# A change to a kernel

A Trainium2 kernel in Tile for eight cores. Each change is traced through the code before it is run; then its result is given, and at the end why.

## The inputs

From the reference program:

~~~python
kernel_name = 'mk_adj_ffn_d2_adj_256_ce8814'
~~~

The reference program's inputs, by name, type and shape, before any split over the cores:

~~~text
x: bfloat16 [2708, 256]
adj: bfloat16 [2708, 2708]
L0_gnn_weight: bfloat16 [256, 256]
L0_gnn_weight_u: bfloat16 [4, 64, 1]
L0_gnn_weight_v: bfloat16 [4, 64, 1]
L0_gnn_bias: bfloat16 [1, 256]
L0_gnn_proj_w: bfloat16 [256, 256]
L0_gnn_proj_b: bfloat16 [256]
L0_ffn_gate_w: bfloat16 [256, 16]
L0_ffn_gate_b: bfloat16 [16]
L0_ffn_w1: bfloat16 [16, 256, 512]
L0_ffn_b1: bfloat16 [16, 512]
L0_ffn_w2: bfloat16 [16, 512, 256]
L0_ffn_b2: bfloat16 [16, 256]
L0_ffn_gamma: bfloat16 [256]
L0_ffn_beta: bfloat16 [256]
L1_gnn_Wqkv: bfloat16 [256, 768]
L1_gnn_bqkv: bfloat16 [768]
L1_gnn_Wout: bfloat16 [256, 256]
L1_gnn_bout: bfloat16 [256]
L1_gnn_graph_bias: bfloat16 [1, 1, 1]
L1_ffn_ln_w: bfloat16 [256]
L1_ffn_ln_b: bfloat16 [256]
L1_ffn_W: bfloat16 [256, 256]
L1_ffn_b: bfloat16 [256]
~~~

## The kernel

This version passes the check below. Parts that the changes do not touch are left out, as marked.

~~~python
import contextlib
import math
import concourse.bass as bass
from concourse import mybir
from concourse.masks import make_identity
BF = mybir.dt.bfloat16
F16 = mybir.dt.float16
F32 = mybir.dt.float32
I32 = mybir.dt.int32
ALU = mybir.AluOpType
ACT = mybir.ActivationFunctionType
AX = mybir.AxisListType
GROUPS = [list(range(8))]
N = 2708
D = 256
BASE = 338
CH = 114
NK = 3
T = CH * NK
TP = 344
NT = 8 * NK
NN = 22
NF = 2688
H = 4
E = 16
EPS = 1e-5
ITERS = 30
LIMIT = 0
def input_shard_spec():
    return {}
def kernel(tc, ins, outs):
    nc = tc.nc
    out = outs[0]
    V, A, G, PE, SP = nc.vector, nc.scalar, nc.gpsimd, nc.tensor, nc.sync
    with contextlib.ExitStack() as es_, contextlib.ExitStack() as moe_stack, contextlib.ExitStack() as a_stack:
        cp = es_.enter_context(tc.sbuf_pool(name="const", bufs=1))
        wp = es_.enter_context(tc.sbuf_pool(name="work", bufs=2))
        mp = moe_stack.enter_context(tc.sbuf_pool(name="moe", bufs=1))
        apool = a_stack.enter_context(tc.sbuf_pool(name="front", bufs=1))
        def cst(shape, dtype, name):
            return cp.tile(shape, dtype, name=name)
        def front(shape, dtype, name):
            return apool.tile(shape, dtype, name=name)
        pid = SP.partition_id()
        x, adj = ins["x"], ins["adj"]
        W = front([128, 2, D], BF, "W")
        A.dma_start(out=W[:], in_=ins["L0_gnn_weight"][:].rearrange("(k p) d -> p k d", p=128))
# ... lines 48 to 52 left out
        A.dma_start(out=x_own[:], in_=x[bass.ds(A.partition_id() * BASE, T), :].rearrange("(k p) c -> p k c", p=CH))
        xT = front([128, 2, 2720], BF, "xT")
        xTe = front([128, 2, 16], BF, "xTe")
        SP.dma_start_transpose(out=xT[:, :, 0:1024], in_=x[0:1024, :])
        adjN = front([128, NN, 352], BF, "adjN")
        adjNe = front([128, NN - 1, 16], BF, "adjNe")
        SP.dma_start_transpose(out=adjN[:, 0:8, 0:336], in_=adj[bass.ds(pid * BASE, 336), 0:1024])
        SP.dma_start_transpose(out=adjNe[:], in_=adj[bass.ds(pid * BASE + T - 16, 16), 0:NF])
        SP.dma_start_transpose(out=xT[:, :, 1024:2704], in_=x[1024:2704, :])
        SP.dma_start_transpose(out=xTe[:], in_=x[2692:2708, :])
        SP.dma_start_transpose(out=adjN[:, 8:NN - 1, 0:336], in_=adj[bass.ds(pid * BASE, 336), 1024:NF])
        pT = front([128, 2, D], BF, "pT")
        SP.dma_start_transpose(out=pT[:], in_=ins["L0_gnn_proj_w"][:])
        fT = front([128, 2, D], BF, "fT")
        SP.dma_start_transpose(out=fT[:], in_=ins["L1_ffn_W"][:])
# ... lines 68 to 70 left out
        w1 = mp.tile([128, E, 2, 512], BF, name="w1")
# ... lines 72 to 74 left out
        SP.dma_start(out=wqkv[:], in_=ins["L1_gnn_Wqkv"][:].rearrange("(k p) d -> p k d", p=128))
        wout = cst([128, 2, D], BF, "wout")
        SP.dma_start(out=wout[:], in_=ins["L1_gnn_Wout"][:].rearrange("(k p) d -> p k d", p=128))
# ... lines 78 to 104 left out
        neghalf = cst([128, 1], F32, "neghalf")
# ... lines 106 to 116 left out
        G.dma_start(out=vecs[0:64, :], in_=ins["L0_ffn_b1"][:].rearrange("e (k p) -> (e k) p", p=128))
        G.dma_start(out=vecs[64:70, :], in_=ins["L1_gnn_bqkv"][:].rearrange("(k p) -> k p", p=128))
        G.dma_start(out=vecs[70:72, :], in_=ins["L1_ffn_ln_w"][:].rearrange("(k p) -> k p", p=128))
        G.dma_start(out=vecs[72:74, :], in_=ins["L1_ffn_ln_b"][:].rearrange("(k p) -> k p", p=128))
# ... lines 121 to 124 left out
        rows = cst([1, 4, D], BF, "rows")
        G.dma_start(out=rows[:, 0, :], in_=ins["L1_gnn_bout"][:].unsqueeze(0))
        G.dma_start(out=rows[:, 1, :], in_=ins["L1_ffn_b"][:].unsqueeze(0))
        G.dma_start(out=rows[:, 2, :], in_=ins["L1_gnn_bqkv"][512:768].unsqueeze(0))
        G.dma_start(out=rows[:, 3, 0:E], in_=ins["L0_ffn_gate_b"][:].unsqueeze(0))
        gb_in = cst([128, 1], BF, "gb_in")
        G.dma_start(out=gb_in[:], in_=ins["L1_gnn_graph_bias"][0, :, :].to_broadcast([128, 1]))
        gw = cst([128, 2, E], BF, "gw")
        G.dma_start(out=gw[:], in_=ins["L0_ffn_gate_w"][:].rearrange("(k p) e -> p k e", p=128))
        b2 = cst([E, D], BF, "b2")
        G.dma_start(out=b2[:], in_=ins["L0_ffn_b2"][:])
# ... lines 136 to 142 left out
        hot = mp.tile([E, E, 128], F16, name="hot")
# ... lines 144 to 147 left out
        with tc.psum_pool(name="ps0", bufs=1) as pp:
            def misc(shape, dtype=F32):
                return pp.tile(shape, dtype, name="misc", tag="misc", bufs=1)
            def center(src, dst_of):
                n = src.shape[2]
                for kc in range(2):
                    m = pp.tile([128, 512], F32, name="cen", tag="at", bufs=2)
                    for k2 in range(2):
                        lhs = cenf if src.dtype == F32 else cenm
                        PE.matmul(m[:, 0:n], lhsT=lhs[:, int(k2 != kc), :], rhs=src[:, k2, :],
                                  start=k2 == 0, stop=k2 == 1)
                    A.copy(dst_of(kc), m[:, 0:n])
            for n in range(18):
                wm = pp.tile([128, 512], F32, name="wm", tag="sp", bufs=2)
# ... lines 162 to 174 left out
            def squares(eng, a, b):
                eng.tensor_tensor(x2T[:, :, a:b], xT[:, :, a:b], xT[:, :, a:b], op=ALU.mult)
            def log_var(s, p, n, tag):
                m2 = wp.tile([p, n], F32, name="m2" + tag, tag="m2" + tag, bufs=1)
                V.tensor_tensor(m2[:], s[:, :, 8], s[:, :, 8], op=ALU.mult)
                vv = wp.tile([p, n], F32, name="vv" + tag, tag="vv" + tag, bufs=1)
                V.scalar_tensor_tensor(vv[:], s[:, :, 9], 1.0 / D, m2[:], op0=ALU.mult, op1=ALU.subtract)
                V.tensor_scalar(vv[:], vv[:], 0.0, None, op0=ALU.max)
                lv = wp.tile([p, n], F32, name="lv" + tag, tag="lv" + tag, bufs=1)
                A.activation(lv[:], vv[:], ACT.Ln, bias=epst[0:p])
                return lv
            def stats(a, b):
                sp_ = pp.tile([128, b - a, 16], F32, name="stp", tag="misc", bufs=1)
                for t in range(a, b):
                    p = min(128, N - t * 128)
                    for kc in range(2):
                        PE.matmul(sp_[0:p, t - a, 0:9], lhsT=xT[:, kc, t * 128:t * 128 + p], rhs=Wf[:, kc, 256:265],
                                  start=kc == 0, stop=kc == 1)
                    for kc in range(2):
                        PE.matmul(sp_[0:p, t - a, 9:10], lhsT=x2T[:, kc, t * 128:t * 128 + p], rhs=ones[:, 0:1],
                                  start=kc == 0, stop=kc == 1)
                return sp_
            def keep_stats(a, b, sp_):
                if b == NN:
                    V.tensor_copy(st[:, a:b - 1, :], sp_[:, 0:b - 1 - a, 0:10])
                    V.tensor_copy(st[0:20, b - 1, :], sp_[0:20, b - 1 - a, 0:10])
                else:
                    V.tensor_copy(st[:, a:b, :], sp_[:, :, 0:10])
            def support(t):
                p = min(128, N - t * 128)
                sp_ = pp.tile([128, D], F32, name="sp", tag="sp", bufs=2)
                for kc in range(2):
                    PE.matmul(sp_[0:p, :], lhsT=xT[:, kc, t * 128:t * 128 + p], rhs=Wf[:, kc, 0:D],
                              start=kc == 0, stop=kc == 1)
                A.copy(s_sb[0:p, t, :, 0:64], sp_[0:p, :].rearrange("p (h o) -> p h o", o=64))
            def factors(a, b, tag, lv):
                n = b - a
                rs = wp.tile([128, n], F32, name="rs" + tag, tag="rs" + tag, bufs=1)
                A.activation(rs[:], lv[:], ACT.Exp, scale=-0.5)
                rb = rs[:].unsqueeze(2).to_broadcast([128, n, 4])
                V.tensor_tensor(F1[:, a:b], st[:, a:b, 0:4], rb, op=ALU.mult)
                A.activation(q1[:, a:b], F1[:, a:b], ACT.Exp, scale=0.8)
                A.activation(s_sb[:, a:b, :, 64], F1[:, a:b], ACT.Exp, scale=0.2)
                V.tensor_tensor(C1[:, a:b], s_sb[:, a:b, :, 64], rb, op=ALU.mult)
            def scale_support(a, b):
                for t in range(a, b):
                    p = min(128, N - t * 128)
                    G.tensor_tensor(s_sb[0:p, t, :, 0:64], s_sb[0:p, t, :, 0:64],
                                    C1[0:p, t, :].unsqueeze(2).to_broadcast([p, H, 64]), op=ALU.mult)
            e_of = {}
            def spread(t):
                p = min(128, N - t * 128)
                e_ = wp.tile([128, H, TP], BF, name="e0", tag="big", bufs=3)
                for h in reversed(range(H)):
                    V.tensor_scalar(e_[0:p, h, :], r_bc[0:p, h, :], q1[0:p, t, h:h + 1], None, op0=ALU.max)
                e_of[t] = e_
            def attend(t, ahead=True):
                p = min(128, N - t * 128)
                if t not in e_of:
# ... lines 234 to 248 left out
            SPLIT = 8
# ... lines 250 to 252 left out
            for kc in range(2):
                tp = pp.tile([128, NK, CH], BF, name="tpx", tag="at", bufs=2)
# ... lines 255 to 258 left out
            fo = pp.tile([CH, NK, 16], F32, name="fo", tag="at", bufs=2)
# ... lines 260 to 274 left out
            if True:
                for k in range(NK):
                    dg = wp.tile([CH, H, CH], BF, name="dg", tag="dg", bufs=3)
                    V.tensor_tensor(dg[:], ident[0:CH, 0:CH].unsqueeze(1).to_broadcast([CH, H, CH]),
                                    rr[:, k, :].unsqueeze(2).to_broadcast([CH, H, CH]), op=ALU.mult)
                    rp = pp.tile([128, H, CH], F32, name="rp", tag="at", bufs=2)
# ... lines 281 to 291 left out
            for k in range(NK):
                a = pp.tile([128, H, 65], F32, name="acc%d" % k, tag="acc%d" % k)
# ... lines 294 to 311 left out
            def adj_t(t):
                c0 = BASE * (t // NK) + CH * (t % NK)
                at = pp.tile([CH, NK, CH], BF, name="at", tag="at", bufs=2)
                for k in range(NK):
                    PE.transpose(at[:, k, :], adj_sb[:, k, c0:c0 + CH], ident[0:CH, 0:CH])
                A.copy(adjT[:, t, :], at[:].rearrange("p k q -> p (k q)"))
# ... lines 318 to 334 left out
            at = pp.tile([20, NK, CH], BF, name="atl", tag="at", bufs=2)
# ... lines 336 to 359 left out
            rec = wp.tile([CH, NK, H], F32, name="rec", tag="rec", bufs=1)
# ... lines 361 to 367 left out
        def taker(pool, tags=None, **kw):
            def take(shape, dtype, name):
                if tags is None:
                    return pool.tile(shape, dtype, name=name, tag=name, **kw)
                tag, bufs = tags[name if name in tags else None]
                return pool.tile(shape, dtype, name=name, tag=tag, bufs=bufs)
            return take
        def row_stats(src, tag):
            p = src.shape[0]
            s6 = wp.tile([p, 6], F32, name="s6" + tag, tag="s6", bufs=4)
            mv = wp.tile([p, 2], F32, name="mv" + tag, tag="mv", bufs=4)
            V.bn_stats(out=s6[:], in_=src)
            V.bn_aggr(out=mv[:], in_=s6[:])
            lv = wp.tile([p, 1], F32, name="lv" + tag, tag="lvc", bufs=4)
            A.activation(lv[:], mv[:, 1:2], ACT.Ln, bias=epst[0:p])
            rs = wp.tile([p, 1], F32, name="rs" + tag, tag="rsc", bufs=4)
            A.activation(rs[:], lv[:], ACT.Exp, scale=-0.5)
            return mv[:, 0:1], rs[:]
        def layernorm_chunk(src, dst, tag):
            mean, rs = row_stats(src, tag)
            V.tensor_scalar(dst, src, mean, rs, op0=ALU.subtract, op1=ALU.mult)
        def chunk_T(pool, src, dst, k, copy):
            tp = pool([128, 2, CH], F16, "rt")
            for kc in range(2):
                PE.transpose(tp[:, kc, :], src[:, kc * 128:(kc + 1) * 128], id16[0:CH, 0:CH])
            copy(dst[:, :, k * CH:(k + 1) * CH], tp[:])
# ... lines 394 to 396 left out
        w2 = mp2.tile([128, E, 4, D], BF, name="w2")
        for e in range(0, E, 2):
            SP.dma_start(out=w2[:, e:e + 2], in_=ins["L0_ffn_w2"][e:e + 2].rearrange("e (k p) d -> p e k d", p=128))
        xn1 = mp2.tile([CH, NK, D], F16, name="xn1")
        x2 = mid.tile([CH, NK, D], F32, name="x2")
        x2h = mid.tile([CH, 2, NK, D], BF, name="x2h")
        xb2 = mid.tile([CH, NK, D], F16, name="xb2")
        xT2 = mid.tile([128, 2, T], F16, name="xT2")
        k_own = mid.tile([128, 2 * T], F16, name="k_own")
        xnT = mp2.tile([128, 2, T], F16, name="xnT")
        gT = mp2.tile([E, T], F16, name="gT")
        xb = mp2.tile([CH, NK, D], F32, name="xb")
        KW, VW = 2 * T, NK * H * 65
        qT = mid.tile([128, H, T], F16, name="qT")
        v_own = mid.tile([128, VW], F16, name="v_own")
        x4 = mid.tile([128, NK, D], BF, name="x4")
        H2 = [[mid.tile([128, 2, 128], F16, name="h2_%d_%d" % (k, b)) for b in range(2)] for k in range(NK)]
        def moe_prepare(alloc):
            gn = wp.tile([CH, NK, E], F16, name="gn", tag="gn", bufs=1)
            gtp = alloc([E, NK, CH], F16, "gtp")
            for k in range(NK):
# ... lines 418 to 423 left out
                ls = wp.tile([CH, E], F32, name="ls", tag="ls", bufs=3)
                V.tensor_copy(ls[:], lg[:])
                m8 = wp.tile([CH, 8], F32, name="m8", tag="m8", bufs=3)
                V.max(out=m8[:], in_=ls[:])
                nm = wp.tile([CH, 1], F32, name="nm", tag="nm", bufs=3)
                V.tensor_scalar(nm[:], m8[:, 0:1], -1.0, None, op0=ALU.mult)
                ge = wp.tile([CH, E], F32, name="ge", tag="ge", bufs=3)
                A.activation(ge[:], ls[:], ACT.Exp, bias=nm[:])
                gm = wp.tile([CH, E], F32, name="gm", tag="gm", bufs=3)
                gs = wp.tile([CH, 1], F32, name="gs", tag="gs", bufs=3)
# ... lines 434 to 440 left out
        def experts(pp, accm, beside):
            hms = {}
            for n in range(E + 1):
                if n < E:
                    hs = wp.tile([128, 4, T], BF, name="hs", tag="big", bufs=3)
                    hms[n] = wp.tile([128, 4, T], BF, name="hm", tag="bigm", bufs=3)
                    for f in range(4):
                        hp = pp.tile([128, T], F32, name="hp", tag="hp", bufs=4)
# ... lines 449 to 452 left out
                    gp = pp.tile([128, T], F32, name="gp", tag="gp", bufs=1)
                    PE.matmul(gp[:], lhsT=hot[:, n, :], rhs=gT[:], start=True, stop=True)
                    g_bc = wp.tile([128, T], BF, name="g_bc", tag="g_bc", bufs=3)
# ... lines 456 to 466 left out
        def residual(accm):
            for k in range(NK):
                PE.matmul(accm[k][:], lhsT=gT[:, k * CH:(k + 1) * CH], rhs=b2[:], start=True, stop=False,
                          skip_group_check=True)
                PE.matmul(accm[k][:], lhsT=id16[0:CH, 0:CH], rhs=xn1[:, k, :], start=False, stop=False,
                          skip_group_check=True)
        def experts_loop(take, accm):
            residual(accm)
            g_bc = wp.tile([128, T], BF, name="g_bcl", tag="g_bc", bufs=3)
            hs = wp.tile([128, 4, T], BF, name="hsl", tag="big", bufs=3)
            hm = wp.tile([128, 4, T], BF, name="hml", tag="bigm", bufs=3)
# ... lines 478 to 497 left out
        def count_ok(src, limit, n, name):
            p, m = src.shape
            sq = wp.tile([p, m], F32, name="sq" + name, tag="sq", bufs=1)
            V.tensor_tensor(sq[:], src, src, op=ALU.mult)
            V.tensor_scalar(sq[:], sq[:], limit * limit, None, op0=ALU.is_le)
            c = wp.tile([p, 1], F32, name="c" + name, tag="okc", bufs=2)
            V.tensor_reduce(c[:], sq[:], op=ALU.add, axis=AX.X)
            V.tensor_scalar(violations[0:p, n:n + 1], c[:], m - 0.5, None, op0=ALU.is_lt)
# ... lines 506 to 508 left out
        flags = cst([1, 2], I32, "flags")
        V.memset(violations[:], 0.0)
        V.memset(onesf[:], 1.0)
        def check(e, pp):
            if e < 8:
                vb = wp.tile([CH, 3 * T], BF, name="vb", tag="vb", bufs=1)
# ... lines 515 to 527 left out
            elif e == 13:
                raise_flag(0, bad[:, 1:2], pp.tile([128, T], F32, name="gp", tag="gp", bufs=1)[0:1, 0:1])
        def raise_flag(n, src, psum):
            PE.matmul(psum, lhsT=src, rhs=onesf[0:src.shape[0], :], start=True, stop=True)
            V.tensor_scalar(flags[:, n:n + 1], psum, 0.5, None, op0=ALU.is_gt)
        def general_layer0(take):
            with tc.sbuf_pool(name="gen0", bufs=1) as gp_:
                Wg = gp_.tile([128, 2, D], BF, name="Wg")
                SP.dma_start(out=Wg[:], in_=ins["L0_gnn_weight"][:].rearrange("(k p) d -> p k d", p=128))
                ag = gp_.tile([CH, N], BF, name="ag")
                f1d = nc.dram_tensor("f1d", [H, NN * 128], F32)
                for h in range(H):
                    SP.dma_start(out=f1d[h, :].rearrange("(t p) -> p t", p=128), in_=F1[:, :, h])
                sg = gp_.tile([128, NN, H, 65], BF, name="sg")
                V.memset(sg[:], 1.0)
                w = gp_.tile([CH, N], F32, name="wg")
                eg = gp_.tile([CH, N], BF, name="eg")
                eT = gp_.tile([128, NN, CH], BF, name="eT")
                mx = gp_.tile([CH, 1], F32, name="mxg")
                rg = gp_.tile([CH, 1], F32, name="rg")
                def supports(t, row, p):
                    xt = gp_.tile([128, D], BF, name="xt", tag="xt", bufs=2)
                    SP.dma_start(out=xt[0:p, :], in_=row)
                    mean, rs = row_stats(xt[0:p, :], "g")
                    xn = gp_.tile([128, D], F16, name="xng", tag="xng", bufs=2)
                    V.tensor_scalar(xn[0:p, :], xt[0:p, :], mean, rs, op0=ALU.subtract, op1=ALU.mult)
                    xr = gp_.tile([128, 2, 128], F16, name="xr", tag="xr", bufs=2)
# ... lines 555 to 600 left out
        accm = [pa.tile([CH, D], F32, name="accm%d" % k, tag="accm%d" % k) for k in range(NK)]
        with tc.psum_pool(name="ps3", bufs=1) as pp:
# ... lines 603 to 612 left out
            ET = mybir.EngineType
# ... lines 614 to 620 left out
        pp = stages.enter_context(tc.psum_pool(name="ps4", bufs=2))
        ordered = contextlib.ExitStack()
        ordered.enter_context(tc.manual_schedule(engines={ET.PE, ET.Activation, ET.DVE}))
        sb, sc_, kps = {}, {}, {}
        def spread_of(k, src, tag):
            s6 = wp.tile([CH, 6], F32, name="s6" + tag, tag="s6", bufs=4)
            mv = wp.tile([CH, 2], F32, name="mv" + tag, tag="mv_" + tag, bufs=3)
            V.bn_stats(out=s6[:], in_=src)
            V.bn_aggr(out=mv[:], in_=s6[:])
            return mv
        def rstd_of(mv, tag):
            lv = wp.tile([CH, 1], F32, name="lv" + tag, tag="lvc", bufs=4)
            A.activation(lv[:], mv[:, 1:2], ACT.Ln, bias=epst[0:CH])
            rs = wp.tile([CH, 1], F32, name="rs" + tag, tag="rs_" + tag, bufs=3)
            A.activation(rs[:], lv[:], ACT.Exp, scale=-0.5)
            return rs
        def after_experts(k):
            mv = spread_of(k, accm[k][:], "b")
            sb[k] = (mv, rstd_of(mv, "b"))
        def second_residual(k):
            mv, rs = sb[k]
            yn = wp.tile([CH, D], F32, name="yn", tag="big", bufs=3)
            V.scalar_tensor_tensor(yn[:], accm[k][:], mv[:, 0:1], bcd[:, 2, :], op0=ALU.subtract, op1=ALU.mult)
            V.scalar_tensor_tensor(x2[:, k, :], yn[:], rs[:], xb[:, k, :], op0=ALU.mult, op1=ALU.add)
            mv = spread_of(k, x2[:, k, :], "c")
            sc_[k] = (mv, rstd_of(mv, "c"))
        def normalize(k):
            mv, rs = sc_[k]
            nm = wp.tile([CH, 1], F32, name="nmc", tag="nmc", bufs=3)
            V.scalar_tensor_tensor(nm[:], mv[:, 0:1], -1.0, rs[:], op0=ALU.mult, op1=ALU.mult)
            A.activation(xb2[:, k, :], x2[:, k, :], ACT.Identity, scale=rs[:], bias=nm[:])
        def keys(k):
            chunk_T(taker(pp, bufs=1), xb2[:, k, :], xT2, k, A.copy)
            kps[k] = pp.tile([128, 2, CH], F32, name="kp", tag="kp")
            for m in range(2):
                for kc in range(2):
                    PE.matmul(kps[k][:, m, :], lhsT=wqkv[:, kc, (2 + m) * 128:(3 + m) * 128],
                              rhs=xT2[:, kc, k * CH:(k + 1) * CH], start=kc == 0, stop=kc == 1)
        def keep_keys(k):
            V.tensor_tensor(k_own[:].rearrange("p (m i) -> p m i", m=2)[:, :, k * CH:(k + 1) * CH], kps[k][:],
                            vt[:, 66:68].unsqueeze(2).to_broadcast([128, 2, CH]), op=ALU.add)
# ... lines 662 to 678 left out
        moe_stack.close()
        lp = es_.enter_context(tc.sbuf_pool(name="late", bufs=1))
        def cst(shape, dtype, name):
            return lp.tile(shape, dtype, name=name)
# ... lines 683 to 688 left out
        with tc.collective(replica_groups=GROUPS, shared_outs=[kall[:], vall[:]], sems=2) as cc:
            k_recv, v_recv = cc.sems
            cc.remote_dma_broadcast_einops(kall[:, :, 0:KW], k_own[:], remote_sem=k_recv, repeat="R p f -> S p R f")
            for k in range(NK):
                vp = pp.tile([CH, H, 64], F32, name="vp", tag="vp", bufs=2)
                vf = vp[:].rearrange("p h o -> p (h o)")
                for kc in range(2):
                    PE.matmul(vf, lhsT=xT2[:, kc, k * CH:(k + 1) * CH], rhs=wqkv[:, kc, 512:768],
                              start=kc == 0, stop=False)
                PE.matmul(vf, lhsT=ones[0:1, 0:CH], rhs=rows[:, 2, :], start=False, stop=True)
                o0 = k * H * 65
                V.tensor_copy(v_own[0:CH, o0:o0 + H * 65].rearrange("p (h o) -> p h o", o=65)[:, :, 0:64], vp[:])
            cc.remote_dma_broadcast_einops(vall[:], v_own[:], remote_sem=v_recv, repeat="R p f -> S p R f")
            for m in range(2):
                qp = pp.tile([128, T], F32, name="qp", tag="kp")
# ... lines 704 to 706 left out
                for n in range(2):
                    p0 = n * 64
                    A.activation(qT[p0:p0 + 64, 2 * m + n, :], qp[p0:p0 + 64, :], ACT.Identity,
                                 bias=vt[p0:p0 + 64, 64 + m:65 + m])
            ordered.close()
            cc.wait_inc(k_recv, 16, acquire=[kall[:]])
            cc.wait_inc(v_recv, 16, acquire=[vall[:]])
        stages.close()
        x3 = cst([CH, NK, D], F32, "x3")
        with tc.psum_pool(name="ps5", bufs=2) as pp:
            banks = []
            for k in range(2):
                a = pp.tile([128, 6, 65], F32, name="bank%d" % k, tag="bank%d" % k, bufs=1)
                PE.matmul(a[:].rearrange("p a b -> p (a b)"), lhsT=zeros[0:CH, 0:128], rhs=zeros[0:CH, 0:390],
                          start=True, stop=False, skip_group_check=True)
                banks.append(a)
            def acc1(k, h):
                return banks[(k * H + h) // 6][:, (k * H + h) % 6, :]
            units = [(t, h) for t in range(NT) for h in range(H)]
            groups = [units[n:n + 3] for n in range(0, len(units), 3)]
            ready = {}
            def scores(gi):
                grp = groups[gi]
                sp_ = pp.tile([128, 3, 512], F32, name="s1", tag="s1")
                for n, (t, h) in enumerate(grp):
                    r, k = divmod(t, NK)
                    c0 = (h // 2) * T + k * CH
                    PE.matmul(sp_[:, n, 0:T], lhsT=kall[:, r, c0:c0 + 128], rhs=qT[:, h, :], start=True, stop=True)
                es = wp.tile([CH, 3, T], BF, name="es", tag="big", bufs=3)
                A.activation(es[:], sp_[0:CH, :, 0:T], ACT.Exp, scale=0.125)
                em = em1[gi % 3]
                ev = em[:, 0:3 * T].rearrange("p (n i) -> p n i", i=T)
                n = 0
                while n < 3:
                    m = n
                    while m < 3 and grp[m][0] == grp[n][0]:
                        m += 1
                    V.tensor_tensor(ev[:, n:m, :], es[:, n:m, :],
                                    adjT[:, grp[n][0], :].unsqueeze(1).to_broadcast([CH, m - n, T]), op=ALU.mult)
                    n = m
                ready[gi] = em
            def values(gi):
                em = ready.pop(gi)
                for n, (t, h) in enumerate(groups[gi]):
                    r, kt = divmod(t, NK)
                    o0 = kt * H * 65 + h * 65
                    for k in range(NK):
                        c0 = n * T + k * CH
                        PE.matmul(acc1(k, h), lhsT=em[:, c0:c0 + 128], rhs=vall[0:CH, r, o0:o0 + 65],
                                  start=False, stop=t == NT - 1, skip_group_check=True)
            ET = mybir.EngineType
            with tc.manual_schedule(engines={ET.PE, ET.Activation, ET.DVE}):
# ... lines 759 to 764 left out
            o1 = cst([CH, NK, D], F16, "o1")
            rec = wp.tile([CH, NK * H], F32, name="rec1", tag="rec1", bufs=1)
            for b in range(2):
                V.reciprocal(rec[:, b * 6:b * 6 + 6], banks[b][0:CH, :, 64])
            o1f = o1[:].rearrange("p k (h o) -> p (k h) o", o=64)
            for b in range(2):
                V.tensor_tensor(o1f[:, b * 6:b * 6 + 6, :], banks[b][0:CH, :, 0:64],
                                rec[:, b * 6:b * 6 + 6].unsqueeze(2).to_broadcast([CH, 6, 64]), op=ALU.mult)
            tc.keep_in_program_order(A.preload_act_table_set("silu_and_others"))
        xn3 = cst([CH, NK, D], F16, "xn3")
        s6d = cst([CH, NK, 6], F32, "s6d")
        mvd = cst([CH, NK, 2], F32, "mvd")
        oT = cst([128, 2, T], F16, "oT")
        rsd = cst([CH, NK], F32, "rsd")
        vd = cst([CH, NK], F32, "vd")
        def project_out(pp):
            for k in range(NK):
                chunk_T(taker(pp, bufs=2), o1[:, k, :], oT, k, A.copy)
                op_ = pp.tile([CH, D], F32, name="op", tag="op", bufs=3)
                PE.matmul(op_[:], lhsT=ones[0:1, 0:CH], rhs=rows[:, 0, :], start=True, stop=False)
                for n in range(2):
                    PE.matmul(op_[:], lhsT=ident[0:CH, 0:CH], rhs=x2h[:, n, k, :], start=False, stop=False)
                for kc in range(2):
                    PE.matmul(op_[:], lhsT=oT[:, kc, k * CH:(k + 1) * CH], rhs=wout[:, kc, :],
                              start=False, stop=kc == 1)
                V.bn_stats(out=s6d[:, k, :], in_=op_[:])
                A.copy(x3[:, k, :], op_[:])
                V.bn_aggr(out=mvd[:, k, :], in_=s6d[:, k, :])
                V.tensor_scalar(vd[:, k:k + 1], mvd[:, k, 1:2], EPS, None, op0=ALU.add)
                G.tensor_tensor(rsd[:, k:k + 1], vd[:, k:k + 1], neghalf[0:CH], op=ALU.pow)
                V.tensor_scalar(xn3[:, k, :], x3[:, k, :], mvd[:, k, 0:1], rsd[:, k:k + 1],
                                op0=ALU.subtract, op1=ALU.mult)
        def general_layer1(pp):
            with tc.sbuf_pool(name="gen1", bufs=1) as gp_:
                am = gp_.tile([CH, 8, T], BF, name="am")
                keep = gp_.tile([CH, 8, T], BF, name="keep")
                V.memset(keep[:], 1.0)
                euler = gp_.tile([CH, 8], F32, name="euler")
                V.memset(euler[:], math.e)
                V.memset(keep[:, 1:8, 0:4], 0.0)
                m01 = gp_.tile([CH, 8, T], BF, name="m01b")
                gbm = gp_.tile([CH, 8, T], F32, name="gbm")
                low = gp_.tile([CH, 8, T], F32, name="low")
                sc = gp_.tile([CH, 8, T], F32, name="scg")
                pg = gp_.tile([CH, 8, T], BF, name="pg")
                pT_ = gp_.tile([CH, NT, CH], BF, name="pTg")
                mx = gp_.tile([CH, 1], F32, name="mxh")
                rg = gp_.tile([CH, 1], F32, name="rgh")
                with tc.For_i(0, NK, 1) as k:
                    for r in range(8):
                        SP.dma_start(out=am[:, r, :], in_=adj[bass.ds(pid * BASE + k * CH, CH), r * BASE:r * BASE + T])
                    V.tensor_scalar(m01[:], am[:], 0.0, None, op0=ALU.not_equal)
                    V.tensor_scalar(gbm[:], am[:], gb_bc[0:CH], None, op0=ALU.mult)
                    V.tensor_scalar(low[:], m01[:], -1.0, 1e9, op0=ALU.add, op1=ALU.mult)
                    with tc.For_i(0, H // 2, 1) as h2:
                        for hl in range(2):
                            for r in range(8):
                                ps = pp.tile([CH, T], F32, name="scp", tag="scp", bufs=1)
                                PE.matmul(ps[:], lhsT=qT[:].rearrange("p h i -> p (h i)")
                                          [:, bass.ds(h2 * 2 * T + k * CH + hl * T, CH)],
                                          rhs=kall[:, r, bass.ds(h2 * T, T)], start=True, stop=True)
                                V.scalar_tensor_tensor(sc[:, r, :], ps[:], 0.125, gbm[:, r, :],
                                                       op0=ALU.mult, op1=ALU.add)
                            V.tensor_tensor(sc[:], sc[:], m01[:], op=ALU.mult)
                            V.tensor_tensor(sc[:], sc[:], low[:], op=ALU.add)
                            V.tensor_reduce(mx[:], sc[:].rearrange("p r i -> p (r i)"), op=ALU.max, axis=AX.X)
                            V.tensor_scalar(sc[:], sc[:], mx[:], None, op0=ALU.subtract)
                            G.tensor_tensor(sc[:], euler[:].unsqueeze(2).to_broadcast([CH, 8, T]), sc[:], op=ALU.pow)
                            V.tensor_tensor(pg[:], sc[:], keep[:], op=ALU.mult)
                            for t0 in range(0, NT, 8):
                                tp = pp.tile([CH, 8, CH], BF, name="tph", tag="tph", bufs=1)
                                for t in range(t0, t0 + 8):
                                    r, kt = divmod(t, NK)
                                    PE.transpose(tp[:, t - t0, :], pg[:, r, kt * CH:(kt + 1) * CH], ident[0:CH, 0:CH])
                                V.tensor_copy(pT_[:, t0:t0 + 8, :], tp[:])
                            ac = pp.tile([CH, 65], F32, name="ach", tag="ach", bufs=1)
                            for t in range(NT):
                                r, kt = divmod(t, NK)
                                PE.matmul(ac[:], lhsT=pT_[:, t, :],
                                          rhs=vall[0:CH, r, bass.ds(h2 * 130 + (kt * H + hl) * 65, 65)],
                                          start=t == 0, stop=t == NT - 1)
                            V.reciprocal(rg[:], ac[:, 64:65])
                            V.tensor_scalar(o1[:].rearrange("p k c -> p (k c)")
                                            [:, bass.ds(k * D + h2 * 128 + hl * 64, 64)], ac[:, 0:64], rg[:], None,
                                            op0=ALU.mult)
        with tc.psum_pool(name="ps6", bufs=1) as pp:
            project_out(pp)
            inside = wp.tile([CH, NK * H], F32, name="inside", tag="inside", bufs=1)
            V.tensor_scalar(inside[:], rec[:], 1e25, None, op0=ALU.is_le)
            V.scalar_tensor_tensor(inside[:], rec[:], 1e-30, inside[:], op0=ALU.is_ge, op1=ALU.mult)
            V.tensor_reduce(violations[0:CH, 13:14], inside[:], op=ALU.add, axis=AX.X)
            V.scalar_tensor_tensor(bad[0:CH, 0:1], violations[0:CH, 13:14], NK * H - 0.5, bad[0:CH, 0:1],
                                   op0=ALU.is_lt, op1=ALU.add)
            raise_flag(1, bad[0:CH, 0:1], pp.tile([CH, 65], F32, name="ach", tag="ach")[0:1, 0:1])
            with tc.If(nc.values_load(flags[0:1, 1:2], min_val=0, max_val=1) > LIMIT):
                general_layer1(pp)
                project_out(pp)
        G.tensor_tensor(x3[:], x3[:], bpbc[:].unsqueeze(1).to_broadcast([CH, NK, D]), op=ALU.add)
        every = cst([128, 8, NK, D], BF, "every")
        ones16 = cst([1, 128], F16, "ones16")
        V.memset(ones16[:], 1.0)
        ZB = [cst([CH + 1, D], F16, "zb%d" % k) for k in range(NK)]
        DG = [cst([CH + 1, CH], F16, "dgk%d" % k) for k in range(NK)]
        idC = cst([CH, CH], F16, "idC")
        V.tensor_scalar(idC[:], ident[0:CH, 0:CH], float(D), None, op0=ALU.mult)
        for k in range(NK):
            SP.dma_start(out=ZB[k][CH:CH + 1, :], in_=bprow[:])
            SP.dma_start(out=DG[k][CH:CH + 1, :], in_=ones16[0:1, 0:CH])
        ET = mybir.EngineType
        LAST = ITERS * NK
        with tc.psum_pool(name="ps7", bufs=1) as pp, tc.manual_schedule(engines={ET.PE, ET.Activation, ET.DVE, ET.Pool}):
            grs, ys, rss, zzs = {}, {}, {}, {}
            def h2_of(m):
                return H2[m % NK][(m // NK) % 2]
            def gram(m, kc):
                if kc == 0:
                    grs[m] = pp.tile([128, 128], F32, name="gr", tag="gr")
                h2 = h2_of(m)
                PE.matmul(grs[m][:, 0:CH + 2], lhsT=h2[:, kc, :], rhs=h2[:, kc, 0:CH + 2], start=kc == 0, stop=kc == 1)
            def project(m, kc):
                if kc == 0:
                    zzs[m] = pp.tile([128, D], F32, name="zz", tag="zz")
                PE.matmul(zzs[m][:], lhsT=h2_of(m)[:, kc, :], rhs=Gc[:, kc, :], start=kc == 0, stop=kc == 1)
            for n in range(-2, LAST + 1):
                a, b, c = n, n - 1, n - 2
                run_a, run_b, run_c = 0 <= a < LAST, -NK <= b < LAST - NK, -NK <= c < LAST - NK
                if run_c:
                    th = wp.tile([128, 2, CH], F16, name="th", tag="th", bufs=4)
# ... lines 893 to 901 left out
                if run_a:
                    project(a, 1)
                    gr = grs[a]
                    s2 = wp.tile([CH, 1], F32, name="s2", tag="s2", bufs=6)
                    V.tensor_scalar(s2[:], gr[0:CH, CH:CH + 1], gr[0:CH, CH + 1:CH + 2], EPS * D * D,
                                    op0=ALU.mult, op1=ALU.add)
                if run_b and b >= 0:
                    A.mul(DG[b % NK][0:CH, :], idC[:], rss[b][:])
                if run_a:
                    tt = wp.tile([CH, CH], F32, name="tt", tag="tt", bufs=3)
                    ex = wp.tile([CH, 1], F32, name="ex", tag="ex", bufs=6)
                    V.tensor_tensor_reduce(out=tt[:], in0=gr[0:CH, 0:CH], in1=idC[:], scale=1.0, scalar=s2[:],
                                           op0=ALU.mult, op1=ALU.add, accum_out=ex[:])
                    rss[a] = wp.tile([CH, 1], F32, name="rs7", tag="rs7", bufs=6)
                    G.tensor_tensor(rss[a][:], ex[:], neghalf[0:CH], op=ALU.pow)
                    if a < LAST - NK:
                        V.tensor_copy(ZB[a % NK][0:CH, :], zzs[a][0:CH, :])
                    else:
                        k = a % NK
                        rs2 = wp.tile([CH, 1], F32, name="rs2", tag="rs2", bufs=3)
                        V.tensor_scalar(rs2[:], rss[a][:], float(D), None, op0=ALU.mult)
                        V.scalar_tensor_tensor(x4[0:CH, k, :], zzs[a][0:CH, :], rs2[:], x3[:, k, :],
                                               op0=ALU.mult, op1=ALU.add)
                if run_b:
                    k = b % NK
                    ys[b] = [pp.tile([128, CH], F32, name="y%d" % kc, tag="y%d_%d" % (k, kc)) for kc in range(2)]
                    for kc in range(2):
                        if b >= 0:
                            PE.matmul(ys[b][kc][:], lhsT=ZB[k][:, kc * 128:(kc + 1) * 128], rhs=DG[k][:],
                                      start=True, stop=False, skip_group_check=True)
                        else:
                            PE.matmul(ys[b][kc][:], lhsT=xn3[:, k, kc * 128:(kc + 1) * 128], rhs=id16[0:CH, 0:CH],
                                      start=True, stop=False, skip_group_check=True)
                if run_c:
                    for kc in range(2):
                        A.activation(h2_of(c + NK)[:, kc, 0:CH], ys[c][kc][:], ACT.Silu)
                    gram(c + NK, 0)
        with tc.collective(replica_groups=GROUPS, shared_outs=[every[:]], sems=1) as cc:
            (recv,) = cc.sems
            cc.remote_dma_broadcast_einops(every[:].rearrange("p r k c -> p r (k c)"), x4[:].rearrange("p k c -> p (k c)"),
                                           remote_sem=recv, repeat="R p f -> S p R f")
            cc.wait_inc(recv, 16, acquire=[every[:]])
        o3 = out[0:8 * BASE, :].rearrange("(r q) c -> q r c", q=BASE)
        for k in range(NK):
            n = min(CH, BASE - k * CH)
            SP.dma_start(out=o3[k * CH:k * CH + n, :, :], in_=every[0:n, :, k, :])
        SP.dma_start(out=out[8 * BASE:N, :], in_=every[BASE - 2 * CH:CH, 7, 2, :])
~~~

## The check

Each version is built for the chip and then run in the instruction-level simulator with its race detector on. The run must end, and the outputs must be finite and agree with the reference within bounds. A version can fail by a data race, a semaphore race, a deadlock, NaN or inf, wrong values, a read of memory that it has not written, or a refusal by the build. The simulator fills memory that was never written with NaN and refuses most reads of bytes that still belong to an earlier tile. Tile gives a tile its slot at its first write; tiles of one tag take their slots in the order in which the code first writes them, while other ready work may be reordered; a deadlock over slots is found when the kernel is built.

## Change 1, to the kernel above

~~~diff
--- before.py
+++ after.py
@@ -713,7 +713,9 @@
             cc.wait_inc(v_recv, 16, acquire=[vall[:]])
         stages.close()
         x3 = cst([CH, NK, D], F32, "x3")
-        with tc.psum_pool(name="ps5", bufs=2) as pp:
+        tail = contextlib.ExitStack()
+        pp = tail.enter_context(tc.psum_pool(name="ps5", bufs=1))
+        if True:
             banks = []
             for k in range(2):
                 a = pp.tile([128, 6, 65], F32, name="bank%d" % k, tag="bank%d" % k, bufs=1)
@@ -727,7 +729,7 @@
             ready = {}
             def scores(gi):
                 grp = groups[gi]
-                sp_ = pp.tile([128, 3, 512], F32, name="s1", tag="s1")
+                sp_ = ps.tile([128, 3, 512], F32, name="s1", tag="s1", bufs=2)
                 for n, (t, h) in enumerate(grp):
                     r, k = divmod(t, NK)
                     c0 = (h // 2) * T + k * CH
@@ -755,45 +757,40 @@
                         PE.matmul(acc1(k, h), lhsT=em[:, c0:c0 + 128], rhs=vall[0:CH, r, o0:o0 + 65],
                                   start=False, stop=t == NT - 1, skip_group_check=True)
             ET = mybir.EngineType
-            with tc.manual_schedule(engines={ET.PE, ET.Activation, ET.DVE}):
+            with tc.psum_pool(name="ps5s", bufs=2) as ps, tc.manual_schedule(engines={ET.PE, ET.Activation, ET.DVE}):
                 for gi in range(len(groups)):
                     scores(gi)
                     if gi > 1:
                         values(gi - 2)
                 for gi in range(len(groups) - 2, len(groups)):
                     values(gi)
-            o1 = cst([CH, NK, D], F16, "o1")
-            rec = wp.tile([CH, NK * H], F32, name="rec1", tag="rec1", bufs=1)
-            for b in range(2):
-                V.reciprocal(rec[:, b * 6:b * 6 + 6], banks[b][0:CH, :, 64])
-            o1f = o1[:].rearrange("p k (h o) -> p (k h) o", o=64)
-            for b in range(2):
-                V.tensor_tensor(o1f[:, b * 6:b * 6 + 6, :], banks[b][0:CH, :, 0:64],
-                                rec[:, b * 6:b * 6 + 6].unsqueeze(2).to_broadcast([CH, 6, 64]), op=ALU.mult)
-            tc.keep_in_program_order(A.preload_act_table_set("silu_and_others"))
         xn3 = cst([CH, NK, D], F16, "xn3")
         s6d = cst([CH, NK, 6], F32, "s6d")
         mvd = cst([CH, NK, 2], F32, "mvd")
         oT = cst([128, 2, T], F16, "oT")
         rsd = cst([CH, NK], F32, "rsd")
         vd = cst([CH, NK], F32, "vd")
-        def project_out(pp):
-            for k in range(NK):
-                chunk_T(taker(pp, bufs=2), o1[:, k, :], oT, k, A.copy)
-                op_ = pp.tile([CH, D], F32, name="op", tag="op", bufs=3)
-                PE.matmul(op_[:], lhsT=ones[0:1, 0:CH], rhs=rows[:, 0, :], start=True, stop=False)
-                for n in range(2):
-                    PE.matmul(op_[:], lhsT=ident[0:CH, 0:CH], rhs=x2h[:, n, k, :], start=False, stop=False)
-                for kc in range(2):
-                    PE.matmul(op_[:], lhsT=oT[:, kc, k * CH:(k + 1) * CH], rhs=wout[:, kc, :],
-                              start=False, stop=kc == 1)
-                V.bn_stats(out=s6d[:, k, :], in_=op_[:])
-                A.copy(x3[:, k, :], op_[:])
-                V.bn_aggr(out=mvd[:, k, :], in_=s6d[:, k, :])
-                V.tensor_scalar(vd[:, k:k + 1], mvd[:, k, 1:2], EPS, None, op0=ALU.add)
-                G.tensor_tensor(rsd[:, k:k + 1], vd[:, k:k + 1], neghalf[0:CH], op=ALU.pow)
-                V.tensor_scalar(xn3[:, k, :], x3[:, k, :], mvd[:, k, 0:1], rsd[:, k:k + 1],
-                                op0=ALU.subtract, op1=ALU.mult)
+        ops = {}
+        def bias_and_residual(pp, k):
+            if k not in ops:
+                ops[k] = pp.tile([CH, D], F32, name="op%d" % k, tag="op%d" % k)
+            PE.matmul(ops[k][:], lhsT=ones[0:1, 0:CH], rhs=rows[:, 0, :], start=True, stop=False)
+            for n in range(2):
+                PE.matmul(ops[k][:], lhsT=ident[0:CH, 0:CH], rhs=x2h[:, n, k, :], start=False, stop=False)
+        def project_out(pp, k):
+            chunk_T(taker(pp, bufs=2), o1[:, k, :], oT, k, A.copy)
+            for kc in range(2):
+                PE.matmul(ops[k][:], lhsT=oT[:, kc, k * CH:(k + 1) * CH], rhs=wout[:, kc, :],
+                          start=False, stop=kc == 1)
+            A.copy(x3[:, k, :], ops[k][:])
+        def moments_out(k):
+            V.bn_stats(out=s6d[:, k, :], in_=ops[k][:])
+            V.bn_aggr(out=mvd[:, k, :], in_=s6d[:, k, :])
+            V.tensor_scalar(vd[:, k:k + 1], mvd[:, k, 1:2], EPS, None, op0=ALU.add)
+            G.tensor_tensor(rsd[:, k:k + 1], vd[:, k:k + 1], neghalf[0:CH], op=ALU.pow)
+        def normalize_out(k):
+            V.tensor_scalar(xn3[:, k, :], x3[:, k, :], mvd[:, k, 0:1], rsd[:, k:k + 1],
+                            op0=ALU.subtract, op1=ALU.mult)
         def general_layer1(pp):
             with tc.sbuf_pool(name="gen1", bufs=1) as gp_:
                 am = gp_.tile([CH, 8, T], BF, name="am")
@@ -819,7 +816,7 @@
                     with tc.For_i(0, H // 2, 1) as h2:
                         for hl in range(2):
                             for r in range(8):
-                                ps = pp.tile([CH, T], F32, name="scp", tag="scp", bufs=1)
+                                ps = pp.tile([CH, T], F32, name="scp", tag="ach", bufs=1)
                                 PE.matmul(ps[:], lhsT=qT[:].rearrange("p h i -> p (h i)")
                                           [:, bass.ds(h2 * 2 * T + k * CH + hl * T, CH)],
                                           rhs=kall[:, r, bass.ds(h2 * T, T)], start=True, stop=True)
@@ -832,7 +829,7 @@
                             G.tensor_tensor(sc[:], euler[:].unsqueeze(2).to_broadcast([CH, 8, T]), sc[:], op=ALU.pow)
                             V.tensor_tensor(pg[:], sc[:], keep[:], op=ALU.mult)
                             for t0 in range(0, NT, 8):
-                                tp = pp.tile([CH, 8, CH], BF, name="tph", tag="tph", bufs=1)
+                                tp = pp.tile([CH, 8, CH], BF, name="tph", tag="ach", bufs=1)
                                 for t in range(t0, t0 + 8):
                                     r, kt = divmod(t, NK)
                                     PE.transpose(tp[:, t - t0, :], pg[:, r, kt * CH:(kt + 1) * CH], ident[0:CH, 0:CH])
@@ -847,20 +844,48 @@
                             V.tensor_scalar(o1[:].rearrange("p k c -> p (k c)")
                                             [:, bass.ds(k * D + h2 * 128 + hl * 64, 64)], ac[:, 0:64], rg[:], None,
                                             op0=ALU.mult)
-        with tc.psum_pool(name="ps6", bufs=1) as pp:
-            project_out(pp)
+        o1 = cst([CH, NK, D], F16, "o1")
+        rec = cst([CH, NK * H], F32, "rec1")
+        o1f = o1[:].rearrange("p k (h o) -> p (k h) o", o=64)
+        pp = tail.enter_context(tc.psum_pool(name="ps6", bufs=1, reuse_waits="tile"))
+        with tc.manual_schedule(engines={ET.PE, ET.Activation, ET.DVE}):
+            for k in range(2):
+                bias_and_residual(pp, k)
+            A.preload_act_table_set("silu_and_others")
+            for b in range(2):
+                bs = slice(b * 6, b * 6 + 6)
+                V.reciprocal(rec[:, bs], banks[b][0:CH, :, 64])
+                V.tensor_tensor(o1f[:, bs, :], banks[b][0:CH, :, 0:64],
+                                rec[:, bs].unsqueeze(2).to_broadcast([CH, 6, 64]), op=ALU.mult)
             inside = wp.tile([CH, NK * H], F32, name="inside", tag="inside", bufs=1)
             V.tensor_scalar(inside[:], rec[:], 1e25, None, op0=ALU.is_le)
             V.scalar_tensor_tensor(inside[:], rec[:], 1e-30, inside[:], op0=ALU.is_ge, op1=ALU.mult)
             V.tensor_reduce(violations[0:CH, 13:14], inside[:], op=ALU.add, axis=AX.X)
             V.scalar_tensor_tensor(bad[0:CH, 0:1], violations[0:CH, 13:14], NK * H - 0.5, bad[0:CH, 0:1],
                                    op0=ALU.is_lt, op1=ALU.add)
+            project_out(pp, 0)
+            bias_and_residual(pp, 2)
             raise_flag(1, bad[0:CH, 0:1], pp.tile([CH, 65], F32, name="ach", tag="ach")[0:1, 0:1])
-            with tc.If(nc.values_load(flags[0:1, 1:2], min_val=0, max_val=1) > LIMIT):
-                general_layer1(pp)
-                project_out(pp)
+            redo = nc.values_load(flags[0:1, 1:2], min_val=0, max_val=1)
+            moments_out(0)
+            project_out(pp, 1)
+            project_out(pp, 2)
+            normalize_out(0)
+        with tc.If(redo > LIMIT):
+            general_layer1(pp)
+            for k in range(NK):
+                bias_and_residual(pp, k)
+                project_out(pp, k)
+            moments_out(0)
+            normalize_out(0)
+        with tc.manual_schedule(engines={ET.PE, ET.Activation, ET.DVE}):
+            moments_out(1)
+            moments_out(2)
+            normalize_out(1)
+            normalize_out(2)
+        tail.close()
         G.tensor_tensor(x3[:], x3[:], bpbc[:].unsqueeze(1).to_broadcast([CH, NK, D]), op=ALU.add)
-        every = cst([128, 8, NK, D], BF, "every")
+        every = [cst([128, 8, D], BF, "every%d" % k) for k in range(NK)]
         ones16 = cst([1, 128], F16, "ones16")
         V.memset(ones16[:], 1.0)
         ZB = [cst([CH + 1, D], F16, "zb%d" % k) for k in range(NK)]
@@ -936,13 +961,14 @@
                     for kc in range(2):
                         A.activation(h2_of(c + NK)[:, kc, 0:CH], ys[c][kc][:], ACT.Silu)
                     gram(c + NK, 0)
-        with tc.collective(replica_groups=GROUPS, shared_outs=[every[:]], sems=1) as cc:
-            (recv,) = cc.sems
-            cc.remote_dma_broadcast_einops(every[:].rearrange("p r k c -> p r (k c)"), x4[:].rearrange("p k c -> p (k c)"),
-                                           remote_sem=recv, repeat="R p f -> S p R f")
-            cc.wait_inc(recv, 16, acquire=[every[:]])
         o3 = out[0:8 * BASE, :].rearrange("(r q) c -> q r c", q=BASE)
+        with tc.collective(replica_groups=GROUPS, shared_outs=[t[:] for t in every], sems=NK) as cc:
+            for k in range(NK):
+                cc.remote_dma_broadcast_einops(every[k][:], x4[:, k, :], remote_sem=cc.sems[k],
+                                               repeat="R p f -> S p R f")
+            for k in range(NK):
+                cc.wait_inc(cc.sems[k], 16, acquire=[every[k][:]])
         for k in range(NK):
             n = min(CH, BASE - k * CH)
-            SP.dma_start(out=o3[k * CH:k * CH + n, :, :], in_=every[0:n, :, k, :])
-        SP.dma_start(out=out[8 * BASE:N, :], in_=every[BASE - 2 * CH:CH, 7, 2, :])
+            SP.dma_start(out=o3[k * CH:k * CH + n, :, :], in_=every[k][0:n, :, :])
+        SP.dma_start(out=out[8 * BASE:N, :], in_=every[2][BASE - 2 * CH:CH, 7, :])
~~~

### Trace

1. The hunks, in order.
 - ps5 moves to an ExitStack `tail` with bufs=1. Tags bank0 and bank1 stay.
 - `scores` takes `s1` from a new pool `ps5s` (bufs=2), opened around the scores/values loop.
 - `o1` and `rec` move later, and `rec` goes from `wp` to the late pool. `project_out` is split into `bias_and_residual`, `project_out`, `moments_out` and `normalize_out`, with a dict `ops` of tiles op0..op2.
 - In `general_layer1`, tags `scp` and `tph` become `ach`.
 - ps6 enters `tail` with `reuse_waits="tile"`. Two manual_schedule blocks surround the tail, `values_load` moves out of the `If` line, and `tail.close()` follows.
 - `every` becomes three tiles, broadcast with three semaphores and stored per k.

2. PSUM banks at the scores loop: bank0 and bank1 are 6*65*4 = 1560 B each, one bank each. `s1` is 3*512*4 = 6144 B, three banks, times 2 slots = 6. The total is 8 of 8, with ps5 now down to its two accumulators.
 In the tail: bank0, bank1, op0, op1, op2 (256*4 = 1024 B, one bank each), `rt` with bufs=2, and `ach` with one. That is 2+3+2+1 = 8, so it fits only because scp and tph joined `ach`. ps7 opens after `tail.close()` with gr, zz and six y tags, again 8.

3. Names. `scores` reads `ps`, bound by `with tc.psum_pool(name="ps5s", bufs=2) as ps` before the first call; the `ps` in `general_layer1` is that function's own local. `general_layer1` and `project_out` use `o1`, which is assigned before either is called. `banks` are created from ps5 before `pp` is rebound to ps6, and `values` reaches them through `banks`. `rec` is written by the reciprocals for columns 0:6 and 6:12 before `inside` reads all 12.

4. Are the open accumulation groups safe? On PE: op0 gets bias (start=True), then two residual matmuls; op1 the same; then two transposes into `rt`, then two matmuls into op0 with start=False, stop at kc=1. Per the Trainium skill's page on PSUM, a `first_mm` clears bits over its own 2 KiB bank in the written quadrants only. op0, op1, op2, rt and ach lie in separate banks, since PSUM tiles are padded to a bank, so no start wipes another group's bits. A group left open without skip_group_check already occurs for `gram(c + NK, 0)`, whose group stays open beyond its loop trip. op2 starts after op0 has closed. Each group sums bias, two halves of x2h and two halves of wout, the same five terms as before.

5. Could the manual order lock up? PE: bias 0, bias 1, project 0, bias 2, flag matmul, register load, project 1, project 2. DVE: reciprocal and multiply for b=0 and b=1, the `inside` chain, the flag compare, register load, moments 0, normalize 0. ACT: preload, rt copy and x3 copy for k=0, register load, then the same for k=1 and k=2.
 PE project 0 waits for DVE's o1, which waits for banks finished earlier on PE. The flag matmul waits for `bad` on DVE, which waits for nothing later. The flag compare waits for PE's flag matmul, and PE reaches it after bias 2. The register loads wait for that compare. normalize 0 waits for Pool's pow and ACT's x3, both satisfied earlier. The third `rt` tile needs slot 0, released by ACT's copy for k=0. No arrow points backwards.

6. Is `ach` with one slot sound inside the loops? Per hl: eight `ps` tiles (342*4 = 1368 B), each released by its scalar_tensor_tensor; three `tp` tiles (8*114*2 = 1824 B, under 2048), each released by the copy to pT_; then `ac`, released by the last tensor_scalar. The lifetimes never need to overlap: `ac`'s matmuls read pT_, not `tp`, and same-tag first writes keep code order. The flag's tile is read before the branch register can be loaded. Clear.

7. The taken branch: `ops[k]` already exists, so bias restarts the tile with start=True, clearing bits and overwriting. All of o1 is rewritten, x3 is copied for each k, and moments and normalize run again for k=0. For k=1 and 2 they run after the branch in both cases, so xn3 is right either way. The ops tiles cannot be released earlier, because `moments_out(2)` reads after the `If`. The `redo` value is read once into registers; nothing printed rewrites flags[0:1, 1:2] in between.

8. Does ACT read ops[k] while DVE reads it too? The Trainium skill's PSUM page counts even read against read in one bank and quadrant as a collision. `A.copy(x3[:, k, :], ops[k][:])` and `V.bn_stats(... ops[k][:])` are such a pair, but Tile's same-bank tracking serialises two engines within a tensor, so it closes. The DVE multiplies take one PSUM input (banks) and one SBUF input (rec), as required. Pool touches only vd, rsd and neghalf in SBUF.

9. ps6 banks come from the closed ps5s while bank0 and bank1 live on. op0's first write may land where an `s1` tile was, whose last reader is the Exp of a late group. `reuse_waits="tile"` names the granularity of that wait; its implementation is not printed. All earlier Exps precede that late group's Exp on ACT, whose queue is strict FIFO. Tile's wait likely puts the reads first.

10. The table preload loses `keep_in_program_order` but sits in a block ordering ACT only inside itself, written after the loop's Exps. Only copies follow before Silu in the printed lines, and copy is filler in every set.

11. The last collective. Destination every[k] is [128, 8, 256] and source x4[:, k, :] is [128, 256], the same rank pair as vall and v_own. Each semaphore serves one broadcast and its own wait for 16, so increments of different k cannot mix. Bytes: 3*8*256*2 = 12288, as before; `rec` adds only 64 B to the late pool. Stores: n = 114, 114, 110; the tail is rows 110:114 of every[2] at r=7, giving out rows 2704:2708. x4 rows 114:128 were sent whole before; their initialisation is in left-out lines and the change does not touch it.

12. `G.tensor_tensor(x3...)` after `tail.close()` still follows normalize_out(1) and (2), which read x3 without bpbc, through Tile's dependencies.

13. Weighing: no certain fault was found. The riskiest new access is PE writing op0 into banks that s1 held. The residual doubt lies in `values_load` inside a manual block and the unprinted pool option. The forecast is a pass.

Verdict before the run: it passes the check (chance of passing: 82 in 100).

### Result

The version passed the check.

## Why change 1 passed

A near version read memory that it had not written, or went out of bounds:

~~~text
concourse.bass_interp.WorkerFailure: Worker process crashed during simulation: 1 (exit code 1), 2 (exit code 1), 3 (exit code 1), 4 (exit code 1), 5 (exit code 1), 6 (exit code 1), 7 (exit code 1), 8 (exit code 1)
Worker 1 raised RuntimeError: Attempt to read data for psum tensor op1_3320 (id: 283) accessed memory that's potentially conflicting with
- op1_3019 (line 775, id: 251)
(The other workers' errors are in this exception's `raised`, and on stderr.)
~~~

From that version to this one:

~~~diff
--- before.py
+++ after.py
@@ -773,5 +773,6 @@
         ops = {}
         def bias_and_residual(pp, k):
-            ops[k] = pp.tile([CH, D], F32, name="op%d" % k, tag="op%d" % k)
+            if k not in ops:
+                ops[k] = pp.tile([CH, D], F32, name="op%d" % k, tag="op%d" % k)
             PE.matmul(ops[k][:], lhsT=ones[0:1, 0:CH], rhs=rows[:, 0, :], start=True, stop=False)
             for n in range(2):
~~~

The likeliest break was the accumulator read across the `If`. `bias_and_residual(pp, k)` runs before the branch and again in its arm, while `moments_out(1)` and `moments_out(2)` come after the join. `if k not in ops:` keeps one tile per k: the arm's `start=True` matmul overwrites the existing tile, so `ops[k]` names written data whether or not the arm runs.

The near version differs only there. It made a new `op%d` tile on every call, so Python tracing left `ops[1]` naming the arm's tile. The message says data read for `op1_3320` was "potentially conflicting with" `op1_3019`. The one read of the arm's `op1` tile that no write need precede is `V.bn_stats(out=s6d[:, k, :], in_=ops[k][:])` of `moments_out(1)`, with the arm not taken: the arm's tile had no write and its one slot still belonged to the first tile. That explains op1 rather than op0, whose moments run before the branch and again inside the arm.

The rule, stated with the check and met in the message, is that a tile gets its slot at its first write and most reads of bytes of an earlier tile are refused. Both tiles share a tag with one buffer, so a chip might find the old sum in place; not run.

The trace in hindsight. The forecast was right. Step 7 decided it: "`ops[k]` already exists", with the moments for k=1 and 2 after the branch in both cases. It did not say what a second tile would do when the arm is skipped, and step 13 ranked another access, `s1` to op0, as riskiest.

Step 7's reason for "The ops tiles cannot be released earlier" is too wide: the reads after the join are of op1 and op2, by `moments_out(1)` and `moments_out(2)`, while op0 is last read inside the arm.

Step 8 is false in "Pool touches only vd, rsd and neghalf in SBUF": Pool also works on `sc` and `euler` in the arm, and on `x3` and `bpbc` after it, all in SBUF.

Step 10's "Only copies follow before Silu" left open the left-out lines in the last loop, and step 11 left the rows of `x4` beyond 114 to such lines.

The pass settles, for the simulator, the doubts about `values_load` in the manual block and `reuse_waits="tile"` on the path that ran.

To carry over. When a helper that creates a tile is called both before a `tc.If` and inside its arm, check which tile its name holds at reads after the join, and that this tile is written even when the arm is skipped.
